# A change to a kernel

A Trainium2 kernel in raw Bass. Each change is traced through the code before it is run; then its result is given, and at the end why.

## The inputs

From the reference program:

~~~python
kernel_name = 'mk_early_fusion_d2_tok_img256_r4_7f3a3f'
~~~

The reference program's inputs, by name, type and shape:

~~~text
x: float32 [128, 1, 84, 84]
txt: float32 [128, 32, 64]
L0_tok_W: float32 [7, 64]
L0_tok_b: float32 [64]
L0_attn_c: float32 [1, 64, 64]
L0_ffn_router_w: float32 [8, 64]
L0_ffn_w1: float32 [8, 64, 64]
L0_ffn_b1: float32 [8, 64]
L0_ffn_w2: float32 [8, 64, 64]
L0_ffn_b2: float32 [8, 64]
L1_attn_Wq: float32 [64, 512]
L1_attn_Wk: float32 [64, 512]
L1_attn_Wv: float32 [64, 512]
L1_attn_Wo: float32 [512, 64]
L1_ffn_W1: float32 [64, 256]
L1_ffn_b1: float32 [256]
L1_ffn_Wg: float32 [256, 8]
L1_ffn_bg: float32 [8]
L1_ffn_Wd: float32 [8, 256, 64]
L1_ffn_bd: float32 [8, 64]
~~~

## The kernel

This version passes the check below. Parts that the changes do not touch are left out, as marked.

~~~python
import numpy as np
from contextlib import ExitStack
import concourse.bass as bass
from concourse import mybir
F32 = mybir.dt.float32
F32R = mybir.dt.float32r
ALU = mybir.AluOpType
ACT = mybir.ActivationFunctionType
AX_X = mybir.AxisListType.X
B = 128
IMG = 84
G8 = 8
T = 96
TI = G8 * G8
D = 64
NMAP = 7
NE = 8
HEADS = 8
GB = 4
GT = GB * T
NG = B // GB
CH = NE * D // 128
RING = 4
# ... lines 24 to 26 left out
HC = HID // 128
NT = GT // 128
WIDE = NE * D + NE
# ... lines 30 to 32 left out
BIAS_HIGH, BIAS_LOW = 64, 96
# ... lines 34 to 42 left out
class Norm:
    def __init__(self, sb, sem, tag, nb):
        def two(name, cols):
            return [sb(f"{tag}_{name}{i}", [T, cols], F32) for i in range(2)]
# ... lines 47 to 102 left out
def tokens(nc, sb, pb, sem, A, P):
    CB = 16
    NC = B // CB
    R = 4 * G8
    MAPS = NMAP * G8
    TILES = 4
    PT = CB // TILES
    QC = 4
    CD = D // 4
    with ExitStack() as tmp:
        def scratch(name, shape, dt=F32):
            return tmp.enter_context(nc.sbuf_tensor(name, shape, dt))
        x = [scratch(f"image{i}", [IMG, CB * IMG]) for i in range(4)]
        rows = scratch("row_filters", [IMG, R])
        cols = scratch("col_filters", [IMG, 4 * MAPS])
# ... lines 118 to 120 left out
        spread = [scratch(f"maps_spread{i}", [MAPS + 1, CB * TI]) for i in range(2)]
# ... lines 122 to 129 left out
        ps = [pb(f"tok_ps{i}", [128, 512]) for i in range(8)]
# ... lines 131 to 162 left out
        tile_parts = lambda t: [slice(0, CB)] if t < NC - 1 else [slice(0, CB // 2), slice(CB // 2, CB)]
# ... lines 164 to 167 left out
        for s in range(2):
            at = slice(s * D, (s + 1) * D)
            weights += [(P["wq_raw"][at, :], A["L1_attn_Wq"]), (P["wk_raw"][at, :], A["L1_attn_Wk"]),
                        (P["wv_raw"][at, :], A["L1_attn_Wv"]),
                        (P["router"][at, s * NE:(s + 1) * NE], A["L0_ffn_router_w"].rearrange("e d -> d e")),
                        (P["up_raw"][at, :].rearrange("p (e f) -> p e f", e=NE), w1)]
        weights += [(P["wo_raw"][:, :], A["L1_attn_Wo"].rearrange("(u h) c -> u (h c)", h=HEADS)),
                    (P["rank"][:, :], A["c_rank"]), (P["sel_raw"][:, :], A["c_sel"]),
                    (P["stack_raw"][:, :], A["c_stack"]), (P["centre"][:, :], A["c_centre"]),
                    (P["down"][:, :].rearrange("p (k c) -> p k c", k=CH),
                     A["L0_ffn_w2"].rearrange("(k two) f c -> (two f) k c", two=2)),
                    (P["up_bias"][:, :], A["L0_ffn_b1"].rearrange("(k two) f -> (two f) k", two=2))]
        weights += [(P["bias_raw"][at + i * NE:at + (i + 1) * NE, D:2 * D], A["L0_ffn_b2"]) for at in (0, GATE_COPY) for i in range(2)]
        assert len(weights) == WEIGHT_LOADS
        with nc.Block() as block:
            @block.sync
            def _(sp):
                def load(k):
# ... lines 186 to 189 left out
                    if k == 0:
                        sp.dma_start(cols[:, :], A["c_cols"]).then_inc(filters, 16)
                    sp.dma_start(halves(P["h"][TI:T, k * CB * D:(k + 1) * CB * D], CB),
                                 A["txt"][k * CB:(k + 1) * CB].rearrange("b t d -> t b d")).then_inc(text[k], 16)
                def load_toeplitz(k):
                    at = slice(k * CD * T, (k + 1) * CD * T)
                    sp.dma_start(toeplitz[:, at], A["c_toeplitz"][:, at]).then_inc(toeplitz_loaded, 16)
# ... lines 197 to 206 left out
            def _(pool):
# ... lines 208 to 210 left out
                for t in spread:
# ... lines 212 to 217 left out
                for t in range(NC):
# ... lines 219 to 224 left out
                    for at in tile_parts(t):
                        nc.gpsimd.tensor_tensor(rstd[t % 3][:, at], variance[t % 2][:, at], P["norm_consts"][0][:, at],
                                                ALU.pow).then_inc(rstd_ready, 1)
            @block.tensor
            def _(pe):
# ... lines 230 to 246 left out
                def filter_columns(k):
# ... lines 248 to 250 left out
                    for r in range(4):
                        last = nc.tensor.matmul(ps_maps[k % 2][0:MAPS, 0:128], cols[:, r * MAPS:(r + 1) * MAPS],
                                                z[k % 2][:, r * 128:(r + 1) * 128], start=(r == 0), stop=(r == 3))
                    last.then_inc(mapped, 1)
                def project(k):
# ... lines 256 to 260 left out
                    for b in range(CB):
                        s, n = b % 2, b // 2
                        last = nc.tensor.matmul(ps_tok[k % 2][s * TI:(s + 1) * TI, n * D:(n + 1) * D],
                                                spread[k % 2][:, b * TI:(b + 1) * TI], proj[:, :],
# ... lines 265 to 319 left out
            def _(act):
# ... lines 321 to 332 left out
                def spread_maps(k):
# ... lines 334 to 336 left out
                    to = spread[k % 2][0:MAPS, :].rearrange("p (n j) -> p n j", j=G8)
# ... lines 338 to 379 left out
                nc.scalar.activation(P["value"][:, :], values[:, 0:CH * D], ACT.Copy).then_inc(fold_read, 1)
            @block.vector
            def _(dve):
# ... lines 383 to 399 left out
                def scale_tile(t):
                    for n, at in enumerate(tile_parts(t)):
                        dve.wait_ge(rstd_ready, t + 1 + n)
                        nc.vector.scalar_tensor_tensor(out=some(ub, t)[:, at], in0=halves(deviation[t % 3][:, :], CB)[:, at],
                                                       scalar=float(D) ** 0.5, in1=over(rstd[t % 3][:, at], D),
# ... lines 405 to 412 left out
                for n in range(D // QC):
                    dve.wait_ge(convolved, n + 1)
                    at = hb[:, :, n * QC:(n + 1) * QC]
                    nc.vector.tensor_tensor(at, at, ps[n % 8][0:T, :].rearrange("p (c b) -> p b c", c=QC),
# ... lines 417 to 452 left out
def choice_top(nc, dve, C, P, k, logits):
    at = logits.rearrange("p (b e) -> p b e", e=NE)
    choice_step(dve, C, k, 1, nc.vector.tensor_reduce(C.top[:, :], at, axis=AX_X, op=ALU.max))
    choice_step(dve, C, k, 2, nc.vector.tensor_tensor(by_expert(C.below), at, over(C.top[:, :], NE), ALU.subtract))
    choice_first(nc, dve, C, P, k, 3, C.first)
def choice_next(nc, dve, C, P, k):
    choice_step(dve, C, k, 6, nc.vector.scalar_tensor_tensor(out=C.below[:, :], in0=C.first[:, :], scalar=NEVER,
                                                             in1=C.below[:, :], op0=ALU.mult, op1=ALU.add))
# ... lines 461 to 481 left out
def choice_turn(nc, pe, C, P, k, to):
    pe.wait_ge(C.step_done, (k + 1) * STEPS)
    for i in range(2):
        last = nc.tensor.transpose(to[:, i * T:(i + 1) * T], C.gates[k % 2][:, i * 128:(i + 1) * 128],
                                   P["ident"][0:T, 0:T])
    last.then_inc(C.turned, 1)
# ... lines 488 to 490 left out
def choice_low(nc, dve, C, k, ps):
    dve.wait_ge(C.copied, k + 1)
    nc.vector.tensor_tensor(C.low[k % 2][:, :], ps, C.high[k % 2][:, :].bitcast(F32), ALU.subtract).then_inc(C.rested, 1)
def choice_store(queue, C, P, k, quarter, part, which):
    n = QB // GB // 2
    for i in range(2):
        at = quarter * 2 * n + i * n
        queue.dma_start(P["gates"][which, at:at + n].rearrange("g e b t -> (g e b) t"),
                        part[k % 2][:, i * T:(i + 1) * T].bitcast(F32)).then_inc(P["gates_stored"][quarter], 16)
def route(nc, sb, pb, sem, A, P):
    RB = 8
# ... lines 502 to 504 left out
    PER = NRG // NQ
    WARM_UP = 8
    with ExitStack() as tmp:
        def scratch(name, shape, dt=F32):
            return tmp.enter_context(nc.sbuf_tensor(name, shape, dt))
        C = P["choice"]
# ... lines 511 to 515 left out
        high, low = ([scratch(f"ln2_{n}{i}", [128, PAIRS * T], F32R) for i in range(RING)] for n in ("high", "low"))
        router = scratch("router_centred", [128, 2 * NE])
        minus = scratch("minus_ident", [128, 128], F32R)
        ps_turn = [pb(f"route_turn{i}", [128, 512]) for i in range(2)]
        ps_logit = [pb(f"route_logit{i}", [128, 512]) for i in range(NQ)]
        ps_gates = [pb(f"route_gates{i}", [128, 512]) for i in range(2)]
# ... lines 522 to 528 left out
        stored = [sem(f"ln2_stored{i}") for i in range(RING)]
# ... lines 530 to 537 left out
        with nc.Block() as block:
            @block.vector
            def _(dve):
# ... lines 541 to 561 left out
                for t in range(NRG + 1):
                    if t < NRG:
                        moments(t)
                    if t >= 10 and t % PER == 2:
                        k = t // PER - 2
                        choice_low(nc, dve, C, k, ps_gates[k % 2][:, 0:2 * T])
# ... lines 568 to 575 left out
                    if t == 1:
                        dve.wait_ge(weights_copied, 2)
                        nc.vector.tensor_tensor(P["up_low"][:, :], ps_gates[0][:, :], P["up_high"][:, :].bitcast(F32),
# ... lines 579 to 581 left out
                choice_low(nc, dve, C, NQ - 2, ps_gates[NQ % 2][:, 0:2 * T])
            @block.scalar
            def _(act):
# ... lines 585 to 589 left out
                def copy_turned(t):
                    q, r = t % 2, t % RING
                    act.wait_ge(turned, t + 1)
                    if t >= RING:
                        act.wait_ge(stored[r], 64 * (t // RING))
# ... lines 595 to 598 left out
                def copy_rest(t):
                    q, r = t % 2, t % RING
# ... lines 601 to 606 left out
                nc.scalar.activation(P["up_high"][:, :], ps_gates[0][:, :], ACT.Copy).then_inc(weights_copied, 1)
# ... lines 608 to 626 left out
            def _(pool):
                nc.gpsimd.memset(C.half[:, :], 0.5).then_inc(C.half_set, 1)
                for t in range(NRG):
# ... lines 630 to 640 left out
                    if t == 2:
                        pool.wait_ge(loaded, 16 * WEIGHT_LOADS)
                        nc.gpsimd.memset(P["sel"][:, :].bitcast(F32), 0.0).then_inc(sel_cleared, 1)
                        nc.gpsimd.tensor_copy(P["stack_ident"][:, :], P["stack_raw"][:, :])
                    if t == 4:
                        pool.wait_ge(sel_cleared, 1)
                        nc.gpsimd.tensor_copy(P["sel"][0:2 * NE, :], P["sel_raw"][:, :]).then_inc(sel_cleared, 1)
# ... lines 648 to 659 left out
            def _(sp):
                def store_part(t, part, i):
                    to = P["xs"][i * D:(i + 1) * D, t * RB * T:(t + 1) * RB * T].rearrange(
                        "p (m s t) -> p m s t", s=2, t=T)
                    for s in range(2):
                        sp.dma_start(to[:, :, s, :].bitcast(F32),
                                     part[t % RING][s * D:(s + 1) * D, :].bitcast(F32).rearrange("p (m t) -> p m t", t=T)
                                     ).then_inc(stored[t % RING], 16)
# ... lines 668 to 682 left out
                for s in stored:
                    sp.wait_ge(s, 64 * (NRG // RING))
            @block.tensor
            def _(pe):
# ... lines 687 to 696 left out
                def deduct(t):
                    pe.wait_ge(copied, t + 1)
                    pe.wait_ge(full_copied, t + 1)
                    nc.tensor.matmul(ps_turn[t % 2][:, 0:PAIRS * T], minus[:, :], high[t % RING][:, :], start=False,
                                     stop=True, skip_group_check=True).then_inc(deducted, 1)
                def score(t):
                    pe.wait_ge(full_copied, t + 1)
                    at = ps_logit[t // PER][0:T, (t % PER) * RB * NE:(t % PER + 1) * RB * NE].rearrange(
                        "p (m n) -> p m n", m=PAIRS)
                    for m in range(PAIRS):
                        last = nc.tensor.matmul(at[:, m], full[t % 2][:, m * T:(m + 1) * T], router[:, :],
# ... lines 708 to 713 left out
                for t in range(NRG + 1):
                    if t < NRG:
                        turn(t)
                    if t == 1:
                        pe.wait_ge(weights_copied, 3)
                    if t >= 1:
                        deduct(t - 1)
                        score(t - 1)
                    if t == 8:
                        pe.wait_ge(up_split, 1)
                    if t >= 8 and t % PER == 0:
                        k = t // PER - 2
                        if k >= 2:
                            pe.wait_ge(C.rested, k - 1)
                        choice_turn(nc, pe, C, P, k, ps_gates[k % 2])
                for _ in range(WARM_UP):
                    nc.tensor.matmul(ps_logit[0][:, :], P["up_high"][:, 0:128], P["up_high"][:, :], start=True, stop=True)
def run_bodies(eng, body, first, last, steady_first, steady_last):
    assert (steady_last - steady_first + 1) % 2 == 0
    for g in range(first, steady_first):
        body(g, g % 2, g)
    with eng.Fori(0, (steady_last - steady_first + 1) // 2) as i:
        for k in range(2):
            body(i * 2 + (steady_first + k), (steady_first + k) % 2, None)
    for g in range(steady_last + 1, last + 1):
        body(g, g % 2, g)
class Half:
    def __init__(self, twice):
        self.twice = twice
    def __mul__(self, k):
        assert k % 2 == 0
        return self.twice * (k // 2)
def nth_of_parity(g, q):
    return Half(g + (2 - q))
def within(edge, shift, low=0):
    return edge is None or low <= edge - shift < NG
def at_least(edge, shift, low):
    return edge is None or edge - shift >= low
def run_rings(eng, body, first, last, steady_first, steady_last):
    assert (steady_last - steady_first + 1) % RING == 0
    for g in range(first, steady_first):
        body(g, g % RING, g)
    with eng.Fori(0, (steady_last - steady_first + 1) // RING) as i:
        for k in range(RING):
            body(i * RING + (steady_first + k), (steady_first + k) % RING, None)
    for g in range(steady_last + 1, last + 1):
        body(g, g % RING, g)
def experts(nc, sb, pb, sem, A, P):
    GH = GT // 2
    with ExitStack() as tmp:
        def scratch(name, shape, dt=F32):
            return tmp.enter_context(nc.sbuf_tensor(name, shape, dt))
        L = Norm(scratch, sem, "ln3", GB)
# ... lines 767 to 782 stand in the diff
        gated_ready = sem("ex_gated")
        downed = sem("ex_downed")
        copied = sem("ex_copied")
        turned_back = sem("ex_turned_back")
        updated = sem("ex_updated")
        turned = sem("ex_turned")
        evacuated = sem("ex_turned_copied")
        xn_stored = [sem(f"ex_xn_stored{i}") for i in range(2)]
        xt_stored = [sem(f"ex_xt_stored{i}") for i in range(2)]
        hb = halves(P["h"][:, :], B)
        h_at = lambda g: hb[:, bass.ds(g * GB, GB), :]
# ... lines 794 to 800 stand in the diff
        RUN = (-2, NG + 3, 6, NG - 3)
        WARM_UP = 6
        AHEAD = (NG - 2, NG - 1)
        with nc.Block() as block:
            @block.sync
            def _(sp):
# ... lines 807 to 817 stand in the diff
                        sp.wait_ge(gate_cleared, RING)
                        sp.wait_ge(P["gates_stored"][0], 64)
                    if within(edge, -2):
                        load(g + 2, (r + 2) % RING, edge)
                    if edge == 3:
                        sp.wait_ge(C.copied, LAST + 1)
                        choice_store(sp, C, P, LAST, LAST, C.high, 0)
                        sp.wait_ge(C.rested, LAST + 1)
                        choice_store(sp, C, P, LAST, LAST, C.low, 1)
                    if within(edge, 4):
                        sp.wait_ge(L.normed, g - 3)
                        sp.dma_start(P["xn_dram"][:, bass.ds((g - 4) * GB * D, GB * D)], xn[q][:, :]
                                     ).then_inc(xn_stored[q], 16)
                        sp.wait_ge(evacuated, g - 3)
                        to = P["xt_dram"][:, bass.ds((g - 4) * GT, GT)].rearrange("f (m s t) -> f m s t", s=2, t=T)
                        for s in range(2):
                            sp.dma_start(to[:, :, s, :], xt[q][side(s), :].rearrange("f (m t) -> f m t", t=T)
                                         ).then_inc(xt_stored[q], 16)
                    if edge in AHEAD:
                        t = edge - AHEAD[0]
                        sp.wait_ge(xt_stored[t], 32)
                        load_x(sp, P, t, t)
                    if edge == 5:
                        for k in range(1, LAST + 1):
                            sp.wait_ge(P["gates_stored"][k], 64)
                        with nc.allow_non_contiguous_dma(reason="a few small transposed weights"):
                            for dst, raw in late_loads(A, P):
                                sp.dma_start(dst, raw).then_inc(P["late_loaded"], 16)
                run_rings(sp, body, *RUN)
                for i in range(2):
                    sp.wait_ge(xn_stored[i], 16 * (NG // 2))
# ... lines 849 to 868 stand in the diff
                        pe.wait_ge(copied, g)
                    x = P["xs"][:, bass.ds(g * GT, GT)]
                    nc.tensor.matmul(ps_down[:, 0:GH], P["stack_ident"][:, :], of_half(x, 1), start=True, stop=False,
                                     skip_group_check=True)
                    nc.tensor.matmul(ps_down[:, 0:GH], P["down_bias"][:, :], of_half(gate[r][:, :], 1), start=False,
                                     stop=False, skip_group_check=True)
                    nc.tensor.matmul(ps_down[0:D, 0:GH], P["stack_ident"][:, D:2 * D], of_half(x, 0), start=False,
                                     stop=False, skip_group_check=True)
                    nc.tensor.matmul(ps_down[0:D, 0:GH], P["down_bias"][:, D:2 * D], of_half(gate[r][:, :], 0),
                                     start=False, stop=False, skip_group_check=True)
                def down(g, r, edge):
                    for c in range(CH):
                        pe.wait_ge(gated_ready, g * CH + (c + 1))
                        for s in range(2):
                            last = nc.tensor.matmul(ps_down[side(s), 0:GH], P["down"][:, c * D:(c + 1) * D],
                                                    of_half(cols(gated[r % 2], c), s), start=False, stop=(c == CH - 1),
                                                    skip_group_check=True)
                    last.then_inc(downed, 1)
                def turn_back(g, q, edge):
                    pe.wait_ge(copied, g + 1)
                    if edge == 3:
                        pe.wait_ge(C.rested, LAST + 1)
                    if at_least(edge, 5, 0):
                        pe.wait_ge(evacuated, g - 2)
                    elif at_least(edge, 3, 0):
                        pe.wait_ge(updated, g)
                    for m in range(GB // 2):
                        last = nc.tensor.transpose(ps_misc[0:T, m * 128:(m + 1) * 128],
                                                   y[q][:, m * T:(m + 1) * T], P["ident"][:, :])
                    last.then_inc(turned_back, 1)
                def turn(g, q, edge):
                    pe.wait_ge(L.normed, g + 1)
                    if within(edge, 2):
                        pe.wait_ge(updated, g + 3)
                    else:
                        pe.wait_ge(evacuated, g)
                    for m in range(GB // 2):
                        last = nc.tensor.transpose(ps_misc[:, m * T:(m + 1) * T], xn[q][:, m * 128:(m + 1) * 128],
                                                   P["ident"][0:T, 0:T])
# ... lines 908 to 928 stand in the diff
            @block.scalar
            def _(act):
                def hidden_chunk(g, c, edge):
                    n = g * CH + c
# ... lines 933 to 939 stand in the diff
                    if within(edge, 0):
                        hidden_chunk(g, 0, edge)
                        hidden_chunk(g, 1, edge)
                    if edge == 2:
                        choice_weights(nc, act, C, LAST)
                    if edge == 3:
                        act.wait_ge(P["gates_stored"][LAST - 2], 64)
# ... lines 947 to 960 stand in the diff
                            act.wait_ge(xt_stored[q], nth_of_parity(g - 6, q) * 32)
                        nc.scalar.activation(xt[q][:, :], ps_misc[:, 0:GH], ACT.Copy).then_inc(evacuated, 1)
                run_rings(act, body, *RUN)
            @block.vector
            def _(dve):
                def gate_chunk(g, q, c, edge):
                    dve.wait_ge(activated, g * CH + (c + 1))
# ... lines 968 to 974 stand in the diff
                    main, summed, scaled = (within(edge, s) for s in (0, 3, 4))
# ... lines 976 to 993 stand in the diff
                                                ps_misc[0:T, 0:GB * D].rearrange("p (b x) -> p b x", b=GB),
                                                ALU.add).then_inc(updated, 1)
                    if summed:
                        norm_power(nc, dve, L, g - 3, 1 - q)
# ... lines 998 to 1004 stand in the diff
                        choice_next(nc, dve, C, P, LAST)
                    if edge == 2:
                        choice_weigh(nc, dve, C, LAST)
                run_rings(dve, body, *RUN)
            @block.gpsimd
            def _(pool):
                for t in gate:
                    nc.gpsimd.memset(t[:, :].bitcast(F32), 0.0).then_inc(gate_cleared, 1)
                nc.gpsimd.memset(P["one"][:, :], 1.0).then_inc(score_split, 1)
                nc.gpsimd.tensor_copy(P["score_high"][:, :], P["score"][:, :]).then_inc(score_split, 1)
                pool.wait_ge(score_split, 2)
                nc.gpsimd.tensor_tensor(P["score_low"][:, :], P["score"][:, :], P["score_high"][:, :].bitcast(F32),
                                        ALU.subtract)
                def body(g, r, edge):
                    if within(edge, 3):
                        norm_rstd(nc, pool, L, P["norm_consts"], g - 3, 1 - r % 2)
                    if edge in AHEAD:
                        t = edge - AHEAD[0]
                        split_x(nc, pool, P, t, t)
                run_rings(pool, body, *RUN)
def late_loads(A, P):
    at = BIAS_HIGH
    loads = [(P["up2_raw"][s * D:(s + 1) * D, :], A["L1_ffn_W1"]) for s in range(2)]
    loads += [(P["down2_raw"][:, k * NE * D:(k + 1) * NE * D].rearrange("p (e c) -> p e c", e=NE),
               A["L1_ffn_Wd"][:, k * 128:(k + 1) * 128, :].rearrange("e p c -> p e c")) for k in range(HC)]
    loads += [(P["gate2_raw"][:, :].rearrange("p (k e) -> p k e", k=HC),
               A["L1_ffn_Wg"].rearrange("(k p) e -> p k e", p=128)),
              (P["up2_bias"][:, :], A["L1_ffn_b1"].rearrange("(k p) -> p k", p=128)),
              (P["gate2_bias"][:, :], A["L1_ffn_bg"].unsqueeze(0).to_broadcast([128, NE])),
              (P["bias_rows"][0][at:at + 1, :].rearrange("a (e c) -> a e c", e=NE), A["L1_ffn_bd"].unsqueeze(0)),
              (P["pick_raw"][:, :], A["c_pick"])]
    return loads
def load_x(sp, P, g, q):
    for s in range(2):
        sp.dma_start(P["x_raw"][q][s * D:(s + 1) * D, :], P["xt_dram"][:, bass.ds(g * GT, GT)]
                     ).then_inc(P["x_loaded"][q], 16)
def split_x(nc, pool, P, g, r):
    (xh, xl), x = P["x_parts"], P["x_raw"][r % 2]
    pool.wait_ge(P["x_loaded"][r % 2], nth_of_parity(g, r % 2) * 32)
    nc.gpsimd.tensor_tensor(xh[r][:, :], x, P["one"][:, :].to_broadcast([128, GT]), ALU.mult).then_inc(P["x_high"], 1)
    pool.wait_ge(P["x_high"], g + 1)
    nc.gpsimd.tensor_tensor(xl[r][:, :], x, xh[r][:, :].bitcast(F32), ALU.subtract).then_inc(P["x_low"], 1)
def attention(nc, sb, pb, sem, A, P):
    with ExitStack() as tmp:
        def scratch(name, shape, dt=F32):
            return tmp.enter_context(nc.sbuf_tensor(name, shape, dt))
        L = Norm(scratch, sem, "ln4", GB)
        S = Split(scratch, sem, "ln4", GB)
        xn = [scratch(f"ln4_out{i}", [T, GB * D]) for i in range(2)]
        x = P["x_raw"]
        xh, xl = P["x_parts"]
        xt = [scratch(f"x_tokens{i}", [T, GB * D]) for i in range(2)]
        mh, ml = ([scratch(f"xm_{n}{i}", [128, CH * GT], F32R) for i in range(2)] for n in ("high", "low"))
        attn = [scratch(f"attn{i}", [T, HEADS * T]) for i in range(GB)]
        ax = [scratch(f"attn_x{i}", [128, GB * CH * T]) for i in range(2)]
        y = [scratch(f"attn_sum{i}", [128, GT // 2]) for i in range(2)]
        ps_m = pb("at_xm", [128, 1024])
        ps_s = [pb(f"at_scores{i}", [128, 1024]) for i in range(2)]
        ps_x = [pb(f"at_ax{i}", [128, 512]) for i in range(2)]
# ... lines 1064 to 1076 left out
        updated = sem("at_updated")
        h_stored = sem("at_h_stored")
        hb = halves(P["h"][:, :], B)
        h_at = lambda g: hb[:, bass.ds(g * GB, GB), :]
        side = lambda s: slice(s * D, (s + 1) * D)
        bank = lambda i: slice(i * 512, i * 512 + GT)
        turned_out = ps_m[0:T, :].rearrange("p (m n) -> p m n", m=2)[:, :, GT:GT + 128]
# ... lines 1084 to 1088 left out
        with nc.Block() as block:
            @block.sync
            def _(sp):
                def body(g, r, edge):
# ... lines 1093 to 1096 left out
                    if within(edge, 0):
                        if at_least(edge, 0, 2):
                            sp.wait_ge(applied, (g - 1) * GB)
                        sp.dma_start(xt[q][:, :], P["xn_dram"][:, bass.ds(g * GB * D, GB * D)]
                                     ).then_inc(tokens_loaded[q], 16)
                    if within(edge, 3):
                        sp.wait_ge(updated, g - 2)
                        sp.dma_start(P["h_dram"][bass.ds((g - 3) * GB, GB)].rearrange("b t d -> t b d"),
# ... lines 1105 to 1108 left out
            def _(pe):
                def project(g, r, p, edge):
                    n = g * 2 + p
                    if p == 0:
                        pe.wait_ge(x_low, g + 1)
                        if at_least(edge, 3, 0):
                            pe.wait_ge(updated, g - 2)
# ... lines 1116 to 1124 left out
                def scores(g, r, b, edge):
                    n, q = g * GB + b, r % 2
                    if b == 0:
                        pe.wait_ge(xm_low, (g + 1) * CH)
                    if edge is None or edge * GB + b >= 2:
                        pe.wait_ge(weighed, n - 1)
                    for i, (x, m) in enumerate(((xh[r], mh[q]), (xh[r], ml[q]), (xl[r], mh[q]))):
                        for s in range(2):
                            mv = m[side(s), :].rearrange("p (k b t) -> p k b t", k=CH, b=GB)[:, :, b, :]
# ... lines 1134 to 1136 left out
                def apply(g, q, b):
# ... lines 1138 to 1140 left out
                    for s in range(2):
                        last = nc.tensor.matmul(ps_x[BANK_OF[b]][side(s), 0:CH * T], xt[q][:, b * D:(b + 1) * D],
                                                attn[b][:, s * CH * T:(s + 1) * CH * T], start=True, stop=True)
                    last.then_inc(applied, 1)
                def body(g, r, edge):
                    q, next_r = r % 2, (r + 1) % RING
                    ahead, main, mid = (within(edge, s) for s in (-1, 0, 1))
                    if main:
# ... lines 1149 to 1158 left out
                    if main:
# ... lines 1160 to 1163 left out
                    if mid:
                        pe.wait_ge(kept, g * GB)
                        for k in range(CH):
                            for s in range(2):
                                rhs = ax[1 - q][:, :].rearrange("p (m s k t) -> p m s k t", s=2, k=CH, t=T)[:, :, s, k, :]
                                last = nc.tensor.matmul(ps_x[0][side(s), 0:GT // 2], P["value"][:, k * D:(k + 1) * D],
                                                        rhs, start=(k == 0), stop=(k == CH - 1))
                        last.then_inc(summed, 1)
                    if main:
# ... lines 1173 to 1176 left out
                    if mid:
                        pe.wait_ge(copied, g)
                        pe.wait_ge(xm_low, (g + 2) * CH if ahead else NG * CH)
                        if at_least(edge, 2, 0):
                            pe.wait_ge(updated, g - 1)
# ... lines 1182 to 1185 left out
                    if within(edge, 3):
                        pe.wait_ge(S.low, g - 2)
                        if main:
# ... lines 1189 to 1194 left out
            def _(act):
                def round_projected(g, q, p, edge):
# ... lines 1197 to 1199 left out
                    for s in range(2):
                        k = 2 * p + s
                        nc.scalar.activation(mh[q][:, k * GT:(k + 1) * GT], ps_m[:, bank(s)], ACT.Copy
                                             ).then_inc(xm_high, 1)
                def weigh(g, b, edge):
# ... lines 1205 to 1207 left out
                    nc.scalar.activation(attn[b][:, :].rearrange("p (s n) -> p s n", s=2),
                                         ps_s[b % 2][0:T, :].rearrange("p (s n) -> p s n", s=2)[:, :, 0:CH * T],
                                         ACT.Sigmoid, scale=SEM).then_inc(weighed, 1)
                def body(g, r, edge):
                    q = r % 2
                    ahead, main = within(edge, -1), within(edge, 0)
                    if main:
# ... lines 1215 to 1220 left out
                    if main:
# ... lines 1222 to 1226 left out
                    if within(edge, 1):
# ... lines 1228 to 1230 left out
                        nc.scalar.activation(y[1 - q][:, :], ps_x[0][:, 0:GT // 2], ACT.Copy).then_inc(copied, 1)
                    if main:
                        weigh(g, 3, edge)
                    if within(edge, 3):
                        act.wait_ge(S.turned, g - 2)
                        nc.scalar.activation(P["xs"][:, bass.ds((g - 3) * GT, GT)], ps_x[1][:, 0:GT],
# ... lines 1237 to 1239 left out
            def _(dve):
                def rest_projected(g, q, p, edge):
                    if p == 0 and at_least(edge, 0, 2):
                        dve.wait_ge(scored, (g - 1) * GB)
                    for s in range(2):
                        k = 2 * p + s
                        dve.wait_ge(xm_high, g * CH + (k + 1))
                        at = slice(k * GT, (k + 1) * GT)
                        nc.vector.tensor_tensor(ml[q][:, at], ps_m[:, bank(s)], mh[q][:, at].bitcast(F32),
                                                ALU.subtract).then_inc(xm_low, 1)
                def keep(g, q, b):
                    dve.wait_ge(applied, g * GB + (b + 1))
                    nc.vector.tensor_copy(ax[q][:, b * CH * T:(b + 1) * CH * T],
                                          ps_x[BANK_OF[b]][:, 0:CH * T]).then_inc(kept, 1)
                def body(g, r, edge):
                    q = r % 2
                    ahead, main, mid, tail, last = (within(edge, s) for s in (-1, 0, 1, 2, 3))
                    if tail:
                        dve.wait_ge(updated, g - 1)
# ... lines 1259 to 1275 left out
                    if main:
                        keep(g, q, 0)
                        keep(g, q, 1)
                    if mid:
                        dve.wait_ge(turned_back, g)
                        at = P["h"][:, bass.ds((g - 1) * GB * D, GB * D)].rearrange("p (m n) -> p m n", m=2)
                        nc.vector.scalar_tensor_tensor(out=at, in0=turned_out, scalar=0.0, in1=at, op0=ALU.max,
                                                       op1=ALU.add).then_inc(updated, 1)
                run_rings(dve, body, *RUN)
            @block.gpsimd
            def _(pool):
# ... lines 1287 to 1290 left out
                def split_down(k):
                    at, gate_at = slice(k * WIDE, k * WIDE + NE * D), slice(k * WIDE + NE * D, (k + 1) * WIDE)
                    both(expert_inner(P["down2_high"][:, at]), expert_inner(P["down2_low"][:, at]),
# ... lines 1294 to 1313 left out
                def body(g, r, edge):
                    if at_least(edge, -2, 2) and within(edge, -2):
                        if at_least(edge, -2, RING):
                            pool.wait_ge(scored, (g - 1) * GB)
                        split_x(nc, pool, P, g + 2, (r + 2) % RING)
# ... lines 1319 to 1333 left out
def last_layer(nc, sb, pb, sem, A, P):
    with ExitStack() as tmp:
        def scratch(name, shape, dt=F32):
            return tmp.enter_context(nc.sbuf_tensor(name, shape, dt))
        hidden = scratch("hidden2", [128, HC * GT])
        hh = [scratch(f"hidden_high{i}", [128, HC * GT], F32R) for i in range(2)]
        hl = [scratch(f"hidden_low{i}", [128, HC * GT], F32R) for i in range(2)]
# ... lines 1341 to 1350 left out
        hs = [scratch(f"residual{i}", [128, NT * D]) for i in range(2)]
        ps_up = [pb(f"la_up{i}", [128, 512]) for i in range(HC)]
        ps_y = [pb(f"la_y{i}", [128, 1024]) for i in range(NT)]
        upped = sem("la_upped")
        activated = sem("la_activated")
# ... lines 1356 to 1375 left out
        cols = lambda t, c: t[:, c * GT:(c + 1) * GT]
        v3 = lambda t: t[:, :].rearrange("p (n e) -> p n e", e=NE)
        turned_at = lambda t: ps_up[t % 2][:, GT:GT + 128]
# ... lines 1379 to 1381 left out
        with nc.Block() as block:
            @block.sync
            def _(sp):
                def body(g, q, edge):
                    if within(edge, 0):
                        if at_least(edge, 0, 2):
                            sp.wait_ge(finished, g - 1)
                        sp.dma_start(tiles(hs[q]), h_tiles[:, bass.ds(g * NT, NT), :]).then_inc(loaded[q], 16)
                    if within(edge, 2):
                        sp.wait_ge(finished, g - 1)
                        sp.dma_start(out_tiles[:, bass.ds((g - 2) * NT, NT), :], tiles(y[q])).then_inc(stored[q], 16)
# ... lines 1393 to 1421 left out
            def _(pe):
                def up(g, edge):
                    for c in range(HC):
                        if at_least(edge, -1, 1):
                            pe.wait_ge(activated, g * HC + (c + 1))
                        if c == 0 and at_least(edge, 0, 1):
                            pe.wait_ge(marks_copied, g * NT - 1)
                        x = P["xs"][:, bass.ds((g + 1) * GT, GT)]
                        nc.tensor.matmul(ps_up[c][:, 0:GT], P["up2_high"][:, c * 128:(c + 1) * 128], x,
                                         start=True, stop=False)
                        nc.tensor.matmul(ps_up[c][:, 0:GT], P["up2_low"][:, c * 128:(c + 1) * 128], x,
                                         start=False, stop=True).then_inc(upped, 1)
                def down(g, q, t, edge, third):
# ... lines 1435 to 1443 left out
                    for i in (2 * third, 2 * third + 1):
                        c, factor = i // 3, i % 3
                        tokens = slice(c * GT + t * 128, c * GT + (t + 1) * 128)
# ... lines 1447 to 1454 left out
                def turn_marks(g, t, edge, up_to):
# ... lines 1456 to 1458 left out
                    pe.wait_ge(activated, up_to)
# ... lines 1460 to 1469 left out
                def body(g, q, edge):
                    main, mid = within(edge, 0), within(edge, 1)
# ... lines 1472 to 1474 left out
                    if within(edge, -1):
                        up(g, edge)
                    if main:
# ... lines 1478 to 1480 left out
                    if main:
# ... lines 1482 to 1484 left out
                    if main:
# ... lines 1486 to 1489 left out
                    if main:
# ... lines 1491 to 1500 left out
            def _(act):
                def unit(g, c, edge):
                    if at_least(edge, -1, 1):
                        act.wait_ge(low, g * HC + (c + 1))
                    act.wait_ge(upped, (g + 1) * HC + (c + 1))
                    nc.scalar.activation(cols(hidden, c), ps_up[c][:, 0:GT], ACT.Gelu,
                                         bias=P["up2_bias"][:, c:c + 1]).then_inc(activated, 1)
# ... lines 1508 to 1520 left out
                def body(g, q, edge):
                    ahead, main, mid = (within(edge, s) for s in (-1, 0, 1))
                    before = None if edge is None else edge - 1
                    def round_unit(c):
                        act.wait_ge(activated, (g + 1) * HC + (c + 1))
                        nc.scalar.activation(cols(hh[1 - q], c), cols(hidden, c), ACT.Copy).then_inc(high, 1)
# ... lines 1527 to 1540 left out
                    if main:
# ... lines 1542 to 1548 left out
                    if main:
# ... lines 1550 to 1553 left out
            def _(dve):
                def rest(g, q, c):
                    dve.wait_ge(high, g * HC + (c + 1))
                    nc.vector.tensor_tensor(cols(hl[q], c), cols(hidden, c), cols(hh[q], c).bitcast(F32),
# ... lines 1558 to 1601 left out
                def body(g, q, edge):
                    ahead, main, mid = (within(edge, s) for s in (-1, 0, 1))
# ... lines 1604 to 1606 left out
                    if main:
# ... lines 1608 to 1616 left out
                    if main:
# ... lines 1618 to 1620 left out
                    if main:
# ... lines 1622 to 1624 left out
                    if main:
                        pick(g, q, 0, edge)
                run_bodies(dve, body, *RUN)
def program(nc, A):
# ... lines 1629 to 1632 left out
    with ExitStack() as ctx:
        def sb(name, shape, dt=F32):
            return ctx.enter_context(nc.sbuf_tensor(name, shape, dt))
        def sem(name):
            return ctx.enter_context(nc.semaphore(name))
        P = dict(
            h=sb("h", [T, B * D]),
            up_high=sb("up_high", [128, NE * D], F32R), up_low=sb("up_low", [128, NE * D], F32R),
            router=sb("router", [128, 2 * NE]), stack_ident=sb("stack_ident", [128, 2 * D], F32R),
            down=sb("down", [128, CH * D]), up_bias=sb("up_bias", [128, CH]), down_bias=sb("down_bias", [128, 2 * D], F32R),
            sel=sb("sel", [128, CH * 128], F32R),
            score=sb("score", [128, HEADS * D]), score_high=sb("score_high", [128, HEADS * D], F32R),
            score_low=sb("score_low", [128, HEADS * D], F32R),
            value=sb("value", [128, CH * D]),
# ... lines 1647 to 1659 left out
        for name, shape in (("wq_raw", [128, D * HEADS]), ("wk_raw", [128, D * HEADS]), ("wv_raw", [128, D * HEADS]),
                            ("wo_raw", [D, HEADS * D]), ("up_raw", [128, NE * D]), ("sel_raw", [2 * NE, CH * 128]),
# ... lines 1662 to 1664 left out
        P["xs"] = sb("xs", [128, B * T], F32R)
# ... lines 1666 to 1668 left out
        P["x_parts"] = [[sb(f"x_{n}{i}", [128, GT], F32R) for i in range(RING)] for n in ("high", "low")]
        P["x_raw"] = [P[name][:, 0:GT] for name in ("wq_raw", "wk_raw")]
# ... lines 1671 to 1688 left out
def _constants():
# ... lines 1690 to 1700 left out
    cols = np.zeros((IMG, 4, NMAP, G8))
    for m, (r, c) in enumerate(maps):
        cols[:, r, m, :] = filt[c].T
    sel = np.zeros((2, NE, CH, 2, D))
    for e in range(NE):
        sel[:, e, e // 2, e % 2, :] = 1.0
# ... lines 1707 to 1709 left out
    return {"c_rows": rows.astype(f), "c_cols": cols.reshape(IMG, -1).astype(f), "c_ident": np.eye(128, dtype=f),
            "c_rank": np.tile(NE - np.arange(NE, dtype=f), (T, 1)), "c_stack": np.tile(np.concatenate([np.zeros((D, D)), centre], 1), (2, 1)).astype(f),
            "c_centre": np.kron(np.eye(2), centre).astype(f), "c_sel": sel.reshape(2 * NE, CH * 128).astype(f),
# ... lines 1713 to 1736 left out
~~~

## The check

Each version is built for the chip and then run in the instruction-level simulator with its race detector on. The run must end, and the outputs must be finite and agree with the reference within bounds. A version can fail by a data race, a semaphore race, a deadlock, NaN or inf, wrong values, a read of memory that it has not written, or a refusal by the build. The simulator fills memory that was never written with NaN and refuses most reads of bytes that still belong to an earlier tile.

## Change 1, to the kernel above

~~~diff
--- before.py
+++ after.py
@@ -767,16 +767,17 @@
         xn = [scratch(f"ln3_out{i}", [T, GB * D]) for i in range(2)]
         xt = [scratch(f"ln3_turned{i}", [128, GH]) for i in range(2)]
         gate = [scratch(f"gate_stage{i}", [128, GT], F32R) for i in range(RING)]
+        x_copy = [scratch(f"rounded_again{i}", [128, GT], F32R) for i in range(RING)]
         hidden = scratch("hidden", [128, CH * GT])
         gated = [scratch(f"gated{i}", [128, CH * GT]) for i in range(2)]
         y = [scratch(f"expert_sum{i}", [128, GH]) for i in range(2)]
-        ps_up = [pb(f"ex_up{i}", [128, 512]) for i in range(2)]
-        ps_gate = [pb(f"ex_gate{i}", [128, 512]) for i in range(CH)]
+        ps_up = [pb(f"ex_up{i}", [128, 512]) for i in range(CH)]
+        ps_gate = [pb(f"ex_gate{i}", [128, 512]) for i in range(2)]
         ps_down = pb("ex_down", [128, 512])
         ps_misc = pb("ex_misc", [128, 512])
         gate_cleared = sem("ex_gate_cleared")
         score_split = sem("score_split")
-        gate_loaded = [sem(f"ex_gate_loaded{i}") for i in range(RING)]
+        inputs_loaded = [sem(f"ex_inputs_loaded{i}") for i in range(RING)]
         upped = sem("ex_upped")
         gate_spread = sem("ex_gate_spread")
         activated = sem("ex_activated")
@@ -794,7 +795,7 @@
         cols = lambda t, c: t[:, c * GT:(c + 1) * GT]
         side = lambda s: slice(s * D, (s + 1) * D)
         of_half = lambda ap, s: ap.rearrange("p (m s t) -> p m s t", s=2, t=T)[:, :, s, :]
-        loads_of = lambda g, r: (g - r) * (64 // RING) + 64
+        loads_of = lambda g, r: (g - r) * (80 // RING) + 80
         C = P["choice"]
         LAST = B // QB - 1
         late_gates = ps_misc[:, 256:256 + 2 * T]
@@ -807,11 +808,13 @@
                 def load(g, r, edge):
                     if at_least(edge, -2, RING):
                         sp.wait_ge(downed, g - (RING - 1))
+                    sp.dma_start(x_copy[r][D:2 * D, :].bitcast(F32), P["xs"][0:D, bass.ds(g * GT, GT)].bitcast(F32)
+                                 ).then_inc(inputs_loaded[r], 16)
                     for at in (0, GATE_COPY):
                         for i in range(2):
                             sp.dma_start(gate[r][at + i * NE:at + (i + 1) * NE, :].bitcast(F32),
                                          P["gates"][i, bass.ds(g, 1)].rearrange("o e b t -> (o e) (b t)")
-                                         ).then_inc(gate_loaded[r], 16)
+                                         ).then_inc(inputs_loaded[r], 16)
                 def body(g, r, edge):
                     q = r % 2
                     if edge == -2:
@@ -849,20 +852,23 @@
                     sp.wait_ge(xt_stored[i], 32 * (NG // 2))
             @block.tensor
             def _(pe):
-                def up(g, c, edge):
+                def up(g, r, p, edge):
+                    if at_least(edge, 0, 1):
+                        pe.wait_ge(activated, (g - 1) * CH + 2 * p + 2)
+                    if p == 0:
+                        pe.wait_ge(inputs_loaded[r], loads_of(g, r))
+                    x = P["xs"][:, bass.ds(g * GT, GT)]
+                    at = [slice((2 * p + s) * 128, (2 * p + s + 1) * 128) for s in range(2)]
+                    for s in range(2):
+                        nc.tensor.matmul(ps_up[2 * p + s][:, 0:GT], P["up_high"][:, at[s]], x, start=True, stop=False)
+                    nc.tensor.matmul(ps_up[2 * p][:, 0:GT], P["up_low"][0:D, at[0]], x[0:D, :], start=False,
+                                     stop=True).then_inc(upped, 1)
+                    nc.tensor.matmul(ps_up[2 * p + 1][:, 0:GT], P["up_low"][D:2 * D, at[1]], x_copy[r][D:2 * D, :], start=False,
+                                     stop=True).then_inc(upped, 1)
+                def spread(g, r, c, edge):
                     if at_least(edge, 0, 1) or c >= 2:
-                        pe.wait_ge(activated, g * CH + (c - 1))
-                    x = P["xs"][:, bass.ds(g * GT, GT)]
-                    nc.tensor.matmul(ps_up[c % 2][:, 0:GT], P["up_high"][:, c * 128:(c + 1) * 128], x,
-                                     start=True, stop=False)
-                    nc.tensor.matmul(ps_up[c % 2][:, 0:GT], P["up_low"][:, c * 128:(c + 1) * 128], x,
-                                     start=False, stop=True).then_inc(upped, 1)
-                def spread(g, r, c, edge):
-                    if c == 0:
-                        pe.wait_ge(gate_loaded[r], loads_of(g, r))
-                    if at_least(edge, 0, 1):
-                        pe.wait_ge(gated_ready, (g - 1) * CH + (c + 1))
-                    nc.tensor.matmul(ps_gate[c][:, 0:GT], P["sel"][:, c * 128:(c + 1) * 128], gate[r][:, :],
+                        pe.wait_ge(gated_ready, g * CH + (c - 1))
+                    nc.tensor.matmul(ps_gate[c % 2][:, 0:GT], P["sel"][:, c * 128:(c + 1) * 128], gate[r][:, :],
                                      start=True, stop=True).then_inc(gate_spread, 1)
                 def residual(g, r, edge):
                     if at_least(edge, 1, 1):
@@ -908,21 +914,26 @@
                     last.then_inc(turned, 1)
                 def body(g, r, edge):
                     q = r % 2
-                    for c in range(CH):
-                        if c == CH // 2 and edge == 3:
-                            pe.wait_ge(updated, 1)
-                            choice_turn(nc, pe, C, P, LAST, late_gates)
-                        if c == CH // 2 and within(edge, 1):
-                            residual(g - 1, (r - 1) % RING, edge)
-                        if within(edge, 0):
-                            up(g, c, edge)
-                            spread(g, r, c, edge)
+                    if within(edge, 0):
+                        up(g, r, 0, edge)
+                    if edge == 3:
+                        pe.wait_ge(updated, 1)
+                        choice_turn(nc, pe, C, P, LAST, late_gates)
+                    if within(edge, 1):
+                        residual(g - 1, (r - 1) % RING, edge)
                     if within(edge, 2):
                         turn_back(g - 2, q, edge)
                     if within(edge, 1):
                         down(g - 1, (r - 1) % RING, edge)
+                    if within(edge, 0):
+                        spread(g, r, 0, edge)
+                        spread(g, r, 1, edge)
+                        up(g, r, 1, edge)
                     if within(edge, 4):
                         turn(g - 4, q, edge)
+                    if within(edge, 0):
+                        spread(g, r, 2, edge)
+                        spread(g, r, 3, edge)
                 for _ in range(WARM_UP):
                     nc.tensor.matmul(ps_misc[:, :], P["up_high"][:, 0:128], P["up_high"][:, :], start=True, stop=True)
                 run_rings(pe, body, *RUN)
@@ -933,7 +944,7 @@
                     act.wait_ge(upped, n + 1)
                     if at_least(edge, 0, 1):
                         act.wait_ge(gated_ready, n - 3)
-                    nc.scalar.activation(cols(hidden, c), ps_up[c % 2][:, 0:GT], ACT.Gelu,
+                    nc.scalar.activation(cols(hidden, c), ps_up[c][:, 0:GT], ACT.Gelu,
                                          bias=P["up_bias"][:, c:c + 1]).then_inc(activated, 1)
                 def body(g, r, edge):
                     q = r % 2
@@ -947,14 +958,14 @@
                         choice_high(nc, act, C, LAST, late_gates)
                     if within(edge, 3):
                         norm_square(nc, act, L, g - 3, 1 - q)
-                    if within(edge, 0):
-                        hidden_chunk(g, 2, edge)
-                        hidden_chunk(g, 3, edge)
                     if within(edge, 1):
                         act.wait_ge(downed, g)
                         if at_least(edge, 3, 0):
                             act.wait_ge(turned_back, g - 2)
                         nc.scalar.activation(y[1 - q][:, :], ps_down[:, 0:GH], ACT.Copy).then_inc(copied, 1)
+                    if within(edge, 0):
+                        hidden_chunk(g, 2, edge)
+                        hidden_chunk(g, 3, edge)
                     if within(edge, 4):
                         act.wait_ge(turned, g - 3)
                         if at_least(edge, 6, 0):
@@ -968,7 +979,7 @@
                     dve.wait_ge(gate_spread, g * CH + (c + 1))
                     if c == 0 and at_least(edge, 0, 2):
                         dve.wait_ge(downed, g - 1)
-                    nc.vector.tensor_tensor(cols(gated[q], c), cols(hidden, c), ps_gate[c][:, 0:GT],
+                    nc.vector.tensor_tensor(cols(gated[q], c), cols(hidden, c), ps_gate[c % 2][:, 0:GT],
                                             ALU.mult).then_inc(gated_ready, 1)
                 def body(g, r, edge):
                     q = r % 2
@@ -976,18 +987,13 @@
                     if summed:
                         norm_sum(nc, dve, L, h_at(g - 3), 1 - q)
                         norm_centre(nc, dve, L, h_at(g - 3), g - 3, 1 - q)
+                    if edge == 3:
+                        choice_low(nc, dve, C, LAST, late_gates)
                     if scaled:
                         if at_least(edge, 6, 0):
                             dve.wait_ge(turned, g - 5)
                             dve.wait_ge(xn_stored[q], nth_of_parity(g - 6, q) * 16)
                         norm_scale(nc, dve, L, halves(xn[q][:, :], GB), g - 4, q)
-                    if main:
-                        gate_chunk(g, q, 0, edge)
-                        gate_chunk(g, q, 1, edge)
-                    if edge == 3:
-                        choice_low(nc, dve, C, LAST, late_gates)
-                    if main:
-                        gate_chunk(g, q, 2, edge)
                     if within(edge, 2):
                         dve.wait_ge(turned_back, g - 1)
                         nc.vector.tensor_tensor(h_at(g - 2), h_at(g - 2),
@@ -998,7 +1004,8 @@
                     if within(edge, 2):
                         dve.wait_ge(updated, g - 1)
                     if main:
-                        gate_chunk(g, q, 3, edge)
+                        for c in range(CH):
+                            gate_chunk(g, q, c, edge)
                     if edge == 0:
                         choice_top(nc, dve, C, P, LAST, P["last_logits"][:, :])
                     if edge == 1:
~~~

### Trace

1. The diff, hunk by hunk.
 - Buffers: new `x_copy`, four [128, 384] F32R tiles. `ps_up` grows from 2 to 4 banks and `ps_gate` shrinks from 4 to 2. `gate_loaded` becomes `inputs_loaded`.
 - `loads_of`: 64 becomes 80.
 - Sync `load`: one more DMA, `xs` rows 0:64 into `x_copy[r]` rows 64:128.
 - PE `up`: now takes a pair p of chunks. The `up_low` products use K=64 at rows 0:64 and 64:128. `spread` uses bank `c % 2` and a new wait.
 - PE `body`: reordered around `up`, `residual`, `turn_back`, `down`, `spread`, `turn`.
 - ACT: reads `ps_up[c]`; the copy into `y` goes ahead of chunks 2 and 3.
 - DVE: reads `ps_gate[c % 2]`; `choice_low` moves up, and all four gate chunks go after the update of `h`.

2. Space. PSUM is 4 + 2 + 1 + 1 = 8 banks, as before. SBUF grows by 4 x 1536 = 6144 bytes in the scratch of `experts`. The full total cannot be formed. Attention's printed scratch has `mh`/`ml` at 24 KiB, `attn` at 12 and `ax` at 12. That exceeds the printed scratch here, about 35 KiB with the new tiles, and the common `P` tiles serve both. Space does not look like the failure.

3. Who writes `x_copy` before its read? The DMA fills rows `D:2 * D`, and PE reads only `x_copy[r][D:2 * D, :]`, so the unwritten rows 0:64 are never touched. The source `xs` is complete before the block: `sp.wait_ge(s, 64 * (NRG // RING))` ends `route`. No printed line of this block writes `xs`. Closed.

4. Count of `inputs_loaded`. Each load issues 1 + 4 DMAs, so 80 per trip. For r = 0 and g = 0, 4, 28: `(g - r) * 20 + 80` gives 80, 160, 640. That is the full count after 1, 2 and 8 loads. The Trainium skill on DMA says two transfers sharing a semaphore are proven landed only by the full count; here the wait always asks for all five. Could the load for g+4 add early? It waits `downed >= g + 1`, which is after PE's wait in `up(g, r, 0)`. Closed.

5. Reuse of slot r. The load for g waits `downed, g - 3`, that is `down(g - 4)`. On PE, `up(g-4)` and `spread(g-4)` are in body g-4, and `residual(g-4)` and `down(g-4)` follow in body g-3. The TensorE page states that matmuls start and complete in program order, so every reader of `x_copy[r]` and `gate[r]` has finished.

6. Are the K=64 products right? `up_raw` is loaded into both partition halves with the same `w1`, and `c_centre` is kron(eye(2), centre), so both halves of `up_low` agree. `store_part(t, part, i)` puts part i into rows i*64 of `xs`; its calls are left out, but the list order and the name `rounded_again` suit high = rows 0:64. Then `up_high` times all of x gives Wh(xh + xl), and the new terms give Wl*xh. Only Wl*xl, the product of two rounding remainders, is lost. With that layout the values hold.

7. Do the two row tiles collide in PSUM? Tile 0:64 writes `ps_up[2p]` and tile 64:128 writes `ps_up[2p + 1]`. The PSUM page forbids different row tiles in one bank at once; these are two banks. The earlier full-row matmul into bank 2p+1 uses the whole array. Each bank's start clears only its own bits, so the interleaved groups accumulate correctly. Closed by the bank indices.

8. Reuse of `ps_up`. `up(g, p)` waits `(g - 1) * CH + 2 * p + 2`. For g=1: 2 for banks 0 and 1, 4 for banks 2 and 3. For g=31: 122 and 124. Those are exactly the activations that read the pair. `upped` is raised in chunk order and ACT waits n + 1.

9. Reuse of `ps_gate`. `spread(g, c)` waits `g * CH + (c - 1)`. For g=0, c=2 and 3: 1 and 2. For g=5: 19, 20, 21, 22, where 19 covers chunk index 18, (4, 2), the last reader of bank 0. Correct. The gate data is covered by the wait in `up(g, r, 0)`, earlier on the same engine.

10. Can the new order cycle? Take a middle body g.
 - PE `up(g,0)` needs ACT body g-1. `residual(g-1)` and `turn_back(g-2)` need `copied >= g-1` from ACT body g-1. `down(g-1)` needs DVE chunks of body g-1.
 - `spread` 0 and 1 need `gated_ready` up to 4g, body g-1. `up(g,1)` needs activated 4g.
 - ACT chunks 2 and 3 follow the copy, which waits `downed >= g`; PE has issued `down(g-1)` before `up(g,1)`. No cycle.
 - `turn(g-4)` needs `L.normed >= g-3` and `updated >= g-1`. DVE reaches both before its gate chunks; its update needs `turned_back >= g-1`, already issued.
 - `spread(g,2)` needs 4g+1, chunk (g,0), which needs ACT chunk 0 and `spread(g,0)`. `spread(g,3)` likewise.
 - DVE chunk 2 needs ACT chunk 2, after `up(g,1)`. Closed.

11. First trips. g=0: PE issues `up(0,0)`, spreads 0 and 1, `up(0,1)`, then waits 1 and 2 on `gated_ready`; DVE supplies them. At g=1, `down(0)` waits up to 4, all from body 0. For g = 32 to 35 no main part remains, and the tails wait only on earlier work.

12. Edge 3 and `ps_misc`. PE waits `updated` 1, so DVE has finished its read of `turn_back(0)`, then issues `choice_turn` into columns 256:448. ACT copies; DVE runs `choice_low`, now before `norm_scale` and the update. `turn_back(1)` waits `C.rested, LAST + 1`. If `choice_low` had stayed behind the update, PE and DVE would lock; its new place avoids that. ACT reaches `choice_high` after chunks (3,0) and (3,1), which need 9 and 10 gated from DVE body 2. `choice_weigh` is at the end of DVE body 2, and its ACT part is at edge 2. No cycle.

13. Other moved lines. `y[1 - q]` keeps its `turned_back` wait. `hidden` keeps `gated_ready, n - 3`. `gated[q]` keeps `downed, g - 1`. `dve.wait_ge(updated, g - 1)` still precedes the next body's `norm_sum`. The F32R operand filled through a bitcast DMA has the same form as `gate`, and F32R products starting at partition 64 are an ordinary row tile.

14. Weighing. The riskiest new access is PE's read of `x_copy[r]`, closed by `pe.wait_ge(inputs_loaded[r], loads_of(g, r))` and by `downed` on reuse. What stays open is the unseen order of the `store_part` calls and the exact space. Nothing printed leads to a failure, so the forecast is a pass.

Verdict before the run: it passes the check (chance of passing: 86 in 100).

### Result

The version passed the check. It also gave the right result on a Trainium2 chip.

## Why change 1 passed

A near version deadlocked:

~~~text
DeadlockException: Deadlock detected!
simulate(): machine quiescent with 11 timeline(s) still parked — deadlock:
  Core 0: PE waits for DVE, DVE waits for PE.
  The program has branches, so an instruction said to be still to come may never run.
  Core 0: PE is stuck at I-2233 (EventSemaphore, just before kernel.py:902): choice_gates_rested (Sem156) is 3 and must be >= 4. DVE I-3213 (TensorTensor, kernel.py:493) would add 1, but comes 4 instructions after I-3207, where DVE is stuck.
[cut]
~~~

From that version to this one:

~~~diff
--- before.py
+++ after.py
@@ -988,7 +988,4 @@
                         norm_sum(nc, dve, L, h_at(g - 3), 1 - q)
                         norm_centre(nc, dve, L, h_at(g - 3), g - 3, 1 - q)
-                    if main:
-                        gate_chunk(g, q, 0, edge)
-                        gate_chunk(g, q, 1, edge)
                     if edge == 3:
                         choice_low(nc, dve, C, LAST, late_gates)
@@ -1008,6 +1005,6 @@
                         dve.wait_ge(updated, g - 1)
                     if main:
-                        gate_chunk(g, q, 2, edge)
-                        gate_chunk(g, q, 3, edge)
+                        for c in range(CH):
+                            gate_chunk(g, q, c, edge)
                     if edge == 0:
                         choice_top(nc, dve, C, P, LAST, P["last_logits"][:, :])
~~~

The riskiest place is body 3. PE now issues `turn_back(g - 2, q, edge)` before `spread(g, r, 0, edge)`, and at edge 3 `turn_back` waits `pe.wait_ge(C.rested, LAST + 1)`. Only `choice_low` on DVE raises `C.rested` to that value. `gate_chunk` opens its work behind `dve.wait_ge(gate_spread, g * CH + (c + 1))`, which for g = 3, c = 0 is 13, raised by the later `spread(3, r, 0)`.

So `choice_low` has to precede every gate chunk of body 3 on DVE. In this version it stands right after `norm_centre`, and the loop `for c in range(CH):` comes after the update.

The near version ran chunks 0 and 1 ahead of `choice_low`. Its message fits: PE needs `choice_gates_rested` to go from 3 to 4, and I-3213 would add it but sits behind I-3207, where DVE is stuck, likely in `gate_chunk(3, q, 0)`.

In the kernel before the change those chunks also preceded `choice_low`. They were safe there because PE issued `spread` 0 and 1 of body 3 before `choice_turn` and `turn_back`. The deciding rule comes from the code: two in-order streams must not each wait for a later instruction of the other.

The trace in hindsight. Step 12 decided it: it saw that `choice_low` must run before PE can pass `C.rested, LAST + 1`. Its contrast is false: "If `choice_low` had stayed behind the update". Before the change it stood ahead of the update and behind gate chunks 0 and 1. Those chunks, needing `gate_spread` 13 and 14 from spreads now after `turn_back(1)`, were the danger. Step 10 noted that DVE reaches its update before its gate chunks but did not apply that to edge 3.

Step 6 rested on left-out `store_part` calls and on a guess about how `c_centre` enters `up_low`; the pass settles that the values stay within bounds. Step 2 left the SBUF total open; the pass settles that the build found space. The counts in steps 4, 8 and 9 hold on recounting.

To carry over. When a change moves a producer on one engine behind a wait, as `spread` behind `turn_back` here, check that the other engine reaches the increment for that wait before any instruction needing the moved producer, in the special edge trips too.
